# Cross-attention block followed by a top-2 capacity-limited mixture-of-experts layer

A Trainium2 kernel in raw Bass, and a series of changes to it. Each change is traced through the code, then its result is given.

The kernel handles 64 batch items as 32 pairs. Each round of 16 slots works on up to three pairs at once: `f` in cross-attention, `p` in output projection and routing, and `m` in the experts. The tensor block does all products and transposes in eight PSUM banks that are reused within a round. Scalar and vector move the results to SBUF as high and low parts, while gpsimd computes reciprocal square roots and adds up the expert outputs. Most hand-overs between engines go through a `Signal`, a semaphore whose `at(pair, k)` is the running count after step `k` of a pair and whose `before(pair)` is the count after all earlier pairs.

## The inputs

The reference program's inputs, by name, type and shape:

~~~text
x: float32 [64, 256, 256]
ctx_1024: float32 [64, 77, 256]
g_xattn: float32 [1]
g_ffn: float32 [1]
L0_xattn_Wq: float32 [256, 256]
L0_xattn_Wkv: float32 [256, 512]
L0_xattn_Wfc: float32 [256, 256]
L0_xattn_fc_b: float32 [256]
L0_xattn_qn_w: float32 [64]
L0_xattn_kn_w: float32 [64]
L0_ffn_Wr: float32 [8, 256]
L0_ffn_We: float32 [8, 256, 256]
~~~

## The kernel

This version passes the check below. Parts that the changes do not touch are left out, as marked.

~~~python
from contextlib import ExitStack
import concourse.bass as bass
from concourse import mybir
F32 = mybir.dt.float32
F32R = mybir.dt.float32r
BF16 = mybir.dt.bfloat16
ALU = mybir.AluOpType
ACT = mybir.ActivationFunctionType
AX = mybir.AxisListType
P = 128
B, LQ, D = 64, 256, 256
LK = 77
H, DH = 4, 64
E, TOPK = 8, 2
CAP = int(LQ * TOPK / E * 1.5) + 1
EPS = 1e-5
KC = D // P
BP = 2
PAIRS = B // BP
SUB = LQ // P
T = BP * SUB
TOK = T * P
HK = H * LK
SPLIT_TERMS = ((0, 0), (0, 1), (1, 0))
BIG = 3.0e38
class Pair:
    def __init__(self, j, c):
        self.n = 2 * j + c
        self.half = j + c // 2
        self.parity = c % 2
class Signal:
    def __init__(self, sem, per_pair, unit=1):
        self.sem, self.per_pair, self.unit = sem, per_pair, unit
    def at(self, pair, k=None):
        return (pair.n * self.per_pair + (self.per_pair if k is None else k)) * self.unit
    def before(self, pair, back=1):
        n = pair.n - (back - 1)
        if isinstance(n, int):
            n = max(n, 0)
        return n * (self.per_pair * self.unit)
def build(nc, x, ctx_in, g_xattn, g_ffn, Wq, Wkv, Wfc, fc_b, qn_w, kn_w, Wr, We, out):
    es = ExitStack()
    with es:
        def sb(name, shape, dt=F32):
            return es.enter_context(nc.sbuf_tensor(name, shape, dt))
        def bank(name):
            return es.enter_context(nc.psum_tensor(name, [P, 512], F32))
        def sem(name):
            return es.enter_context(nc.semaphore(name))
        def sig(name, per_pair, unit=1):
            return Signal(sem(name), per_pair, unit)
# ... lines 52 to 94 left out
        s_bias = sb("s_bias", [P, T, H])
        probs = sb("probs", [P, T, HK])
        p_sum = sb("p_sum", [P, T, H])
        p_inv = sb("p_inv", [P, T, H])
        pT = sb("pT", [LK, 2, BP, H, SUB, P], F32R)
        oT = sb("oT", [P, 2, KC, TOK], F32R)
# ... lines 101 to 116 left out
        both = sb("both", [P, T, E], BF16)
        gap = sb("gap", [P, T])
        egap = sb("egap", [P, T])
        den = sb("den", [P, T])
        w_top = sb("w_top", [P, 2, T])
        g_part = sb("g_part", [P, 2, T, E])
        g_all = sb("g_all", [P, T, E])
        gate = sb("gate", [P, 2, T, E])
        acc_v = sb("acc_v", [P, T, D])
        a_out = sb("a_out", [P, 2, E // 2, D])
        a_sum = sb("a_sum", [P, 2, D])
        y = sb("y", [P, T, D])
        bkA, bkB, bkC, bkD, bkE, bkF = (bank(f"bk{c}") for c in "ABCDEF")
        bkM = [bank("bkM0"), bank("bkM1")]
        cT_psum = bkE[:, 0:KC * BP * LK]
        kT_psum = bkD[:, 0:BP * KC * LK].rearrange("p (b m k) -> p b m k", b=BP, m=KC)
        ssq_ps = bkE[:, 0:T * H]
        lg_ps = bkC[:, 0:T * 2 * E].rearrange("p (t a e) -> p t a e", a=2, e=E)
        pos_ps = bkC[:, T * 2 * E:T * 3 * E]
        xT_bank = [bkA, bkB]
        q_bank = [bkA, bkB]
        kv_bank = [bkD, bkE]
        s_bank = [bkA, bkB, bkD, bkE]
        o_bank = [bkF, bkC]
        fc_bank = [bkA, bkB]
        x2T_bank = [bkF, bkC]
        w_in = sem("w_in")
        stage_in = [sem(f"stage_in{n}") for n in range(6)]
        stage_used = sem("stage_used")
        const_ready = sem("const_ready")
        tanh_ready = sem("tanh_ready")
        hi_ready = sem("hi_ready")
        setup_v = sem("setup_v")
        waits_alone = sem("waits_alone")
        x_in = [sem("x_in0"), sem("x_in1")]
        ctx_sem = [sem("ctx_in0"), sem("ctx_in1")]
# ... lines 153 to 170 left out
        k_r_done = sig("k_r_done", 1)
        kn_done = sig("kn_done", BP)
        kT_ps = sig("kT_ps", 1)
        k_hi = sig("k_hi", 2)
# ... lines 175 to 185 left out
        exp_done = sig("exp_done", T)
        p_inv_done = sig("p_inv_done", T)
        probs_done = sig("probs_done", T)
        pT_ps = sig("pT_ps", T)
        pT_hi = sig("pT_hi", T)
# ... lines 191 to 202 left out
        x2T_hi = sig("x2T_hi", KC)
        x2T_lo = sig("x2T_lo", KC)
        lg_done = sig("lg_done", 1)
        lg_lo_done = sig("lg_lo_done", 1)
        top2 = sig("top2", 14)
        egap_done = sig("egap_done", 1)
        GATE_STEPS = 8
        gate_chain = sig("gate_chain", GATE_STEPS)
        pos_done = sig("pos_done", 1)
        CH = T * E // 2
# ... lines 213 to 217 left out
        def chunked(a, n):
            return a.rearrange("p (k f) -> p k f", f=n)
# ... lines 220 to 228 left out
        FRONT_WEIGHTS = 4
        STAGE0_USERS = 3
        SLOTS = T * E // 2
        GAP_STEP, ROUTE_STEPS = 9, 14
        def v_heads(b):
            return kv_bank[b][0:LK, D:2 * D].rearrange("k (m j d) -> k m j d", m=KC, j=2)
        def vz_heads(part, b):
            return vz[:, part, b].rearrange("k m (c d) -> k m c d", d=DH)[:, :, 0:4:3, :]
        def product(out, pairs):
            terms = [(l[a], r[b]) for l, r in pairs for a, b in SPLIT_TERMS]
            for i, (l, r) in enumerate(terms):
                mm = nc.tensor.matmul(out, l, r, start=(i == 0), stop=(i == len(terms) - 1))
            return mm
        LOOPS = (PAIRS - 4) // 2
        def tile_before_last(m, t):
            other = y_done[(t + 2) % T]
            return other.before(m) if t < 2 else other.at(m)
# ... lines 246 to 256 left out
        def _(sp):
# ... lines 258 to 284 left out
            def store(pair, b):
                for t in range(b * SUB, (b + 1) * SUB):
                    sp.wait_ge(y_done[t].sem, y_done[t].at(pair))
                    sp.sem_inc(waits_alone, 1)
                sp.dma_start(out_v[pair.n][:, b], y[:, b * SUB:(b + 1) * SUB].rearrange("p s d -> p (s d)")
                             ).then_inc(y_out[b].sem, 16)
            def step(m, p, f, ahead):
                if ahead:
                    load(ahead)
                store(m, 0)
                store(m, 1)
            pipeline(sp, lambda: load(Pair(0, 2)), step)
            for b in range(BP):
                sp.wait_ge(y_out[b].sem, 16 * PAIRS)
        @block.gpsimd
        def _(pool):
            pool.memset(ident[:], 0.0).then_inc(const_ready, 1)
            pool.memset(before[:], 1.0).then_inc(const_ready, 1)
            pool.memset(upto[:], 1.0).then_inc(const_ready, 1)
            pool.memset(minus_half[:], -0.5).then_inc(const_ready, 1)
            for e in range(E):
                pool.memset(first_weight[:, e:e + 1], float(E - e)).then_inc(const_ready, 1)
            pool.wait_ge(const_ready, 4 + E)
            pool.affine_select(out=ident[:], in_=ident[:], compare_op=ALU.not_equal, fill=1.0, base=0,
                               pattern=[[-1, P]], channel_multiplier=1).then_inc(const_ready, 1)
            pool.affine_select(out=before[:], in_=before[:], compare_op=ALU.is_gt, fill=0.0, base=0,
                               pattern=[[1, P]], channel_multiplier=-1).then_inc(const_ready, 1)
            pool.affine_select(out=upto[:], in_=upto[:], compare_op=ALU.is_ge, fill=0.0, base=0,
                               pattern=[[1, P]], channel_multiplier=-1).then_inc(const_ready, 1)
            def pow_m_half(dst, src, n, parts):
                return nc.gpsimd.tensor_tensor(dst, src, minus_half[0:parts, 0:n], ALU.pow)
            def ln1(f):
                pool.wait_ge(var1_done.sem, var1_done.at(f))
                pool.wait_ge(xn1_done.sem, xn1_done.before(f))
                pow_m_half(rstd1[:], ve1[:], T, P).then_inc(rstd1_done.sem, 1)
            def make_xb(f, t):
                pool.wait_ge(x1_done.sem, x1_done.before(f))
                nc.gpsimd.tensor_tensor(xb[:, t], x_sb[:, f.parity, t], bias_g[:], ALU.add
                                        ).then_inc(xb_done.sem, 1)
            def ln2(p):
                pool.wait_ge(var2_done.sem, var2_done.at(p))
                pool.wait_ge(xn2_done.sem, xn2_done.before(p))
                pow_m_half(rstd2[:], ve2[:], T, P).then_inc(rstd2_done.sem, 1)
            def k_rsqrt(f):
                pool.wait_ge(k_ss_done.sem, k_ss_done.at(f))
                pow_m_half(k_r[:], k_ve[:], BP * H, LK).then_inc(k_r_done.sem, 1)
            def q_rsqrt(f):
                pool.wait_ge(q_ve_done.sem, q_ve_done.at(f))
                pow_m_half(q_r[:].rearrange("p t h -> p (t h)"), q_ve[:], T * H, P
                           ).then_inc(q_r_done.sem, 1)
            def normalise(f, t):
                pool.wait_ge(p_inv_done.sem, p_inv_done.at(f, t + 1))
                pr = probs[:, t].rearrange("p (h k) -> p h k", k=LK)
                nc.gpsimd.tensor_tensor(pr, pr, p_inv[:, t].unsqueeze(2).to_broadcast([P, H, LK]), ALU.mult
                                        ).then_inc(probs_done.sem, 1)
            def finish_tile(m, t):
                o, a = a_out[:, t % 2], a_sum[:, t % 2]
                for i in range(1, 4):
                    if i == 1:
                        pool.wait_ge(a_ready.sem, a_ready.at(m, 2 * t + 1))
                        pool.wait_ge(y_done[(t + 2) % T].sem, tile_before_last(m, t))
                    else:
                        pool.wait_ge(a_ready.sem, a_ready.at(m, 2 * t + 2))
                        pool.wait_ge(a_summed.sem, a_summed.at(m, 3 * t + i - 1))
                    nc.gpsimd.tensor_tensor(a, o[:, 0] if i == 1 else a, o[:, i], ALU.add
                                            ).then_inc(a_summed.sem, 1)
                pool.wait_ge(v_added.sem, v_added.at(m, 4 * (t + 1)))
                pool.wait_ge(a_summed.sem, a_summed.at(m, 3 * t + 3))
                pool.wait_ge(y_out[t // SUB].sem, y_out[t // SUB].before(m))
                nc.gpsimd.tensor_tensor(y[:, t], a, acc_v[:, t], ALU.add).then_inc(y_done[t].sem, 1)
            pool.wait_ge(setup_v, 2)
            def slots(m, p, f):
                if f:
                    ln1(f)
                if p:
                    ln2(p)
                if f:
                    k_rsqrt(f)
                if m:
                    finish_tile(m, 0)
                if f:
                    make_xb(f, 0)
                    make_xb(f, 1)
                    q_rsqrt(f)
                if m:
                    finish_tile(m, 1)
                if f:
                    make_xb(f, 2)
                    make_xb(f, 3)
                    for t in range(T):
                        normalise(f, t)
                if m:
                    finish_tile(m, 2)
                    finish_tile(m, 3)
            def fill():
                slots(None, None, Pair(0, 0))
                slots(None, Pair(0, 0), Pair(0, 1))
            def step(m, p, f, ahead):
                slots(m, p, f)
            pipeline(pool, fill, step)
        @block.scalar
        def _(act):
            act.wait_ge(w_in, 16 * 7)
            nc.scalar.activation(tanh_g[:], tanh_g[:], ACT.Tanh).then_inc(tanh_ready, 1)
            act.wait_ge(tanh_ready, 1)
            for n, (view, src, scale, w) in enumerate(weights):
                act.wait_ge(stage_in[n], 16 * (KC if src.shape[-1] == E else 1))
                if scale is None:
# ... lines 393 to 395 left out
            def copy(dst, src, **kw):
                return nc.scalar.activation(dst, src, ACT.Copy, **kw)
            def ln1(f):
                act.wait_ge(shift1_done.sem, shift1_done.at(f))
                act.wait_ge(xT_ps.sem, xT_ps.before(f))
                for t in range(T):
                    nc.scalar.activation(xn1[:, t], x_sb[:, f.parity, t], ACT.Identity,
                                         scale=rstd1[:, t:t + 1], bias=shift1[:, t:t + 1]
                                         ).then_inc(xn1_done.sem, 1)
# ... lines 405 to 411 left out
            def ctx_hi(f):
                act.wait_ge(cT_ps.sem, cT_ps.at(f))
                act.wait_ge(kv_ps.sem, kv_ps.before(f))
                copy(cT[:, 0], cT_psum.rearrange("p (k c) -> p k c", k=KC)).then_inc(cT_hi.sem, 1)
            def xT_part(f, k):
                act.wait_ge(xT_ps.sem, xT_ps.at(f, k + 1))
                act.wait_ge(q_ps.sem, q_ps.before(f))
                copy(xT[:, 0, k], xT_bank[k][:]).then_inc(xT_hi.sem, 1)
# ... lines 420 to 432 left out
            def k_part(f):
                act.wait_ge(kT_ps.sem, kT_ps.at(f))
                act.wait_ge(s_ps.sem, s_ps.before(f))
                for j in range(2):
                    h = slice(j * DH, (j + 1) * DH)
                    copy(kd[h, 0, :, :, j], kT_psum[h], scale=qk_w[h, 2:3]).then_inc(k_hi.sem, 1)
            def exps(f, t):
                act.wait_ge(s_bias_done.sem, s_bias_done.at(f, t + 1))
                if t == 0:
                    act.wait_ge(pT_ps.sem, pT_ps.before(f))
                for h in range(H):
                    ins = nc.scalar.activation(probs[:, t, h * LK:(h + 1) * LK],
                                               s_bank[t][:, h * LK:(h + 1) * LK], ACT.Exp,
                                               scale=q_r[:, t, h:h + 1], bias=s_bias[:, t, h:h + 1],
                                               accum_out=p_sum[:, t, h:h + 1])
                ins.then_inc(exp_done.sem, 1)
            def pT_part(f, t):
                act.wait_ge(pT_ps.sem, pT_ps.at(f, t + 1))
                act.wait_ge(o_ps.sem, o_ps.before(f))
                copy(pT[:, 0, t // SUB, :, t % SUB], s_bank[t][0:LK, :].rearrange("k (h q) -> k h q", h=H)
                     ).then_inc(pT_hi.sem, 1)
            def o_part(f, m):
                act.wait_ge(o_ps.sem, o_ps.at(f, m + 1))
                act.wait_ge(fc_ps.sem, fc_ps.before(f))
                copy(oT[:, 0, m], o_bank[m][:]).then_inc(o_hi.sem, 1)
            def x2T_part(p, k):
                act.wait_ge(x2T_ps.sem, x2T_ps.at(p, k + 1))
                act.wait_ge(moe_ps.sem, moe_ps.before(p, 2))
                act.wait_ge(lg_done.sem, lg_done.before(p, 2))
                copy(x2T[:, p.parity, 0, k], x2T_bank[k][:]).then_inc(x2T_hi.sem, 1)
            def router_exp(p):
                act.wait_ge(top2.sem, top2.at(p, GAP_STEP))
                act.wait_ge(gate_chain.sem, gate_chain.before(p))
                nc.scalar.activation(egap[:], gap[:], ACT.Exp).then_inc(egap_done.sem, 1)
            def experts(m, c):
                t = c // (E // 2)
                act.wait_ge(moe_ps.sem, moe_ps.at(m, c + 1))
                act.wait_ge(gate_chain.sem, gate_chain.at(m))
                act.wait_ge(y_done[(t + 2) % T].sem, tile_before_last(m, t))
                for i in range(2):
                    e = 2 * (c % (E // 2)) + i
                    ins = nc.scalar.activation(a_out[:, t % 2, (e // 4) * 2 + i],
                                               bkM[1][:, i * D:(i + 1) * D], ACT.Copy,
                                               scale=gate[:, m.parity, t, e:e + 1])
                ins.then_inc(a_ready.sem, 1)
            def slot(k, m, p, f):
                if k == 0 and p:
                    o_part(p, 1)
                if k == 1 and f:
                    ctx_hi(f)
                if k == 2 and f:
                    ln1(f)
                if k == 3 and f:
                    kv(f, 0)
                if k == 4 and f:
                    xT_part(f, 0)
                    xT_part(f, 1)
                    kv(f, 1)
                if k == 5 and p:
                    ln2(p)
                if k == 6 and f:
                    q(f, 0)
                if k == 7 and f:
                    q(f, 1)
                if k == 7 and p:
                    x2T_part(p, 0)
                    x2T_part(p, 1)
                if k == 8 and f:
                    k_part(f)
                if k == 9 and f:
                    exps(f, 0)
                if k == 10 and f:
                    exps(f, 1)
                    exps(f, 2)
                if k == 11 and f:
                    exps(f, 3)
                if k == 13 and f:
                    pT_part(f, 0)
                    pT_part(f, 1)
                if k == 13 and p:
                    router_exp(p)
                if k == 14 and f:
                    pT_part(f, 2)
                    pT_part(f, 3)
                if k == 15 and f:
                    o_part(f, 0)
                if m and k % 2:
                    experts(m, k)
            def fill():
                for f, p in ((Pair(0, 0), None), (Pair(0, 1), Pair(0, 0))):
                    for k in range(SLOTS):
                        slot(k, None, p, f)
            def step(m, p, f, ahead):
                for k in range(SLOTS):
                    slot(k, m, p, f)
            pipeline(act, fill, step)
        @block.vector
        def _(dve):
            dve.memset(kd[:].bitcast(F32).rearrange("p a b c d e -> p (a b c d e)"), 0.0).then_inc(setup_v, 1)
            dve.wait_ge(tanh_ready, 1)
            nc.vector.tensor_scalar(bias_g[:], bias_bc[:], tanh_g[:, 0:1], None, ALU.mult).then_inc(setup_v, 1)
            dve.memset(vz[:].bitcast(F32).rearrange("p a b c d -> p (a b c d)"), 0.0).then_inc(setup_v, 1)
            nc.vector.scalar_tensor_tensor(out=qk_w[:, 2:3], in0=qk_w[:, 0:1], scalar=float(DH) ** -0.5,
                                           in1=qk_w[:, 1:2], op0=ALU.mult, op1=ALU.mult).then_inc(setup_v, 1)
            dve.memset(head_ones[:], 0.0).then_inc(setup_v, 1)
            dve.wait_ge(setup_v, 5)
            for j in range(2):
                dve.memset(head_ones[j * DH:(j + 1) * DH, j:j + 1], 1.0).then_inc(setup_v, 1)
            for n, (view, _, scale, w) in enumerate(weights):
# ... lines 542 to 545 left out
                else:
                    nc.vector.scalar_tensor_tensor(out=w[:, 1], in0=view, scalar=scale,
                                                   in1=w[:, 0].bitcast(F32), op0=ALU.mult,
                                                   op1=ALU.subtract).then_inc(stage_used, 1)
            def lo(dst, src, hi):
                return nc.vector.tensor_tensor(dst, src, hi.bitcast(F32), ALU.subtract)
# ... lines 552 to 561 left out
            def ln1(f):
                dve.wait_ge(x_in[f.parity], 16 * f.half + 16)
                dve.wait_ge(xn1_done.sem, xn1_done.before(f))
                layernorm_stats(f, x_sb[:, f.parity], stats1, mv1, ve1, stats1_done, var1_done, range(T))
            def shift(mv, rstd, dst):
                return nc.vector.scalar_tensor_tensor(out=dst, in0=mv[:, :, 0], scalar=-1.0, in1=rstd[:],
                                                      op0=ALU.mult, op1=ALU.mult)
            def ln1_shift(f):
                dve.wait_ge(rstd1_done.sem, rstd1_done.at(f))
                shift(mv1, rstd1, shift1[:]).then_inc(shift1_done.sem, 1)
            def ln2_shift(p):
                dve.wait_ge(rstd2_done.sem, rstd2_done.at(p))
                shift(mv2, rstd2, shift2[:]).then_inc(shift2_done.sem, 1)
# ... lines 575 to 586 left out
            def ctx_lo(f):
                dve.wait_ge(cT_hi.sem, cT_hi.at(f))
                lo(cT[:, 1], cT_psum.rearrange("p (k c) -> p k c", k=KC), cT[:, 0]).then_inc(cT_lo.sem, 1)
            def xT_part(f, k):
                dve.wait_ge(xT_hi.sem, xT_hi.at(f, k + 1))
                lo(xT[:, 1, k], xT_bank[k][:], xT[:, 0, k]).then_inc(xT_lo.sem, 1)
            def kv(f, b):
# ... lines 594 to 598 left out
                if b == BP - 1:
                    dve.wait_ge(k_ss_done.sem, k_ss_done.at(f, BP))
                    nc.vector.tensor_scalar(k_ve[:], k_ss[:], 1.0 / DH, EPS, ALU.mult, ALU.add
                                            ).then_inc(k_ss_done.sem, 1)
            def k_scale(f):
                dve.wait_ge(k_r_done.sem, k_r_done.at(f))
                for b in range(BP):
                    nc.vector.tensor_tensor(
                        kn[:, b].rearrange("k (h d) -> k h d", d=DH),
                        kv_bank[b][0:LK, 0:D].rearrange("k (h d) -> k h d", d=DH),
                        k_r[:, b * H:(b + 1) * H].unsqueeze(2).to_broadcast([LK, H, DH]), ALU.mult
                    ).then_inc(kn_done.sem, 1)
            def k_part(f):
                for j in range(2):
                    dve.wait_ge(k_hi.sem, k_hi.at(f, j + 1))
                    h = slice(j * DH, (j + 1) * DH)
                    nc.vector.scalar_tensor_tensor(out=kd[h, 1, :, :, j], in0=kT_psum[h], scalar=qk_w[h, 2:3],
                                                   in1=kd[h, 0, :, :, j].bitcast(F32), op0=ALU.mult,
                                                   op1=ALU.subtract).then_inc(k_lo.sem, 1)
            def q(f, m):
                dve.wait_ge(q_hi.sem, q_hi.at(f, m + 1))
                lo(qT[:, 1, m], q_bank[m][:], qT[:, 0, m]).then_inc(q_lo.sem, 1)
            def q_mean(f):
                dve.wait_ge(ssq_done.sem, ssq_done.at(f))
                dve.wait_ge(q_r_done.sem, q_r_done.before(f))
                nc.vector.tensor_scalar(q_ve[:], ssq_ps, 1.0 / DH, EPS, ALU.mult, ALU.add
                                        ).then_inc(q_ve_done.sem, 1)
            def row_max(f, t):
                dve.wait_ge(s_ps.sem, s_ps.at(f, t + 1))
                dve.wait_ge(exp_done.sem, exp_done.before(f))
                nc.vector.tensor_reduce(s_max[:, t], s_bank[t][:, 0:HK].rearrange("p (h k) -> p h k", k=LK),
                                        AX.X, ALU.max).then_inc(s_max_done.sem, 1)
                dve.wait_ge(s_max_done.sem, s_max_done.at(f, t + 1))
                dve.wait_ge(q_r_done.sem, q_r_done.at(f))
                nc.vector.scalar_tensor_tensor(out=s_bias[:, t], in0=s_max[:, t], scalar=-1.0, in1=q_r[:, t],
                                               op0=ALU.mult, op1=ALU.mult).then_inc(s_bias_done.sem, 1)
            def inverse(f, t):
                dve.wait_ge(exp_done.sem, exp_done.at(f, t + 1))
                nc.vector.reciprocal(p_inv[:, t], p_sum[:, t]).then_inc(p_inv_done.sem, 1)
            def pT_part(f, t):
                dve.wait_ge(pT_hi.sem, pT_hi.at(f, t + 1))
                lo(pT[:, 1, t // SUB, :, t % SUB], s_bank[t][0:LK, :].rearrange("k (h q) -> k h q", h=H),
                   pT[:, 0, t // SUB, :, t % SUB]).then_inc(pT_lo.sem, 1)
            def o_part(f, m):
                dve.wait_ge(o_hi.sem, o_hi.at(f, m + 1))
                lo(oT[:, 1, m], o_bank[m][:], oT[:, 0, m]).then_inc(o_lo.sem, 1)
            def x2T_part(p, k):
                dve.wait_ge(x2T_hi.sem, x2T_hi.at(p, k + 1))
                lo(x2T[:, p.parity, 1, k], x2T_bank[k][:], x2T[:, p.parity, 0, k]).then_inc(x2T_lo.sem, 1)
            def route(p):
                n = [0]
                def after(k):
                    dve.wait_ge(top2.sem, top2.at(p, k))
                def did(ins):
                    n[0] += 1
                    ins.then_inc(top2.sem, 1)
                    return n[0]
                def bc(a):
                    return a.unsqueeze(2).to_broadcast([P, T, E])
                weight = first_weight[:].unsqueeze(1).to_broadcast([P, T, E])
                dve.wait_ge(lg_done.sem, lg_done.at(p))
                dve.wait_ge(gate_chain.sem, gate_chain.before(p))
                dve.wait_ge(pos_done.sem, pos_done.before(p))
                nc.vector.tensor_copy(lg_lo[:], lg_ps[:, :, 1]).then_inc(lg_lo_done.sem, 1)
                dve.wait_ge(lg_lo_done.sem, lg_lo_done.at(p))
                k = did(nc.vector.tensor_tensor(lg[:], lg_ps[:, :, 0], lg_lo[:], ALU.add))
                cur = lg
                for i in range(TOPK):
                    after(k)
                    k = did(nc.vector.tensor_reduce(top[:, i], cur[:], AX.X, ALU.max))
                    after(k)
                    if i == 1:
                        gap_at = did(nc.vector.tensor_tensor(gap[:], top[:, 1], top[:, 0], ALU.subtract))
                        assert gap_at == GAP_STEP
                    k = did(nc.vector.tensor_tensor(eq[:], cur[:], bc(top[:, i]), ALU.is_ge))
                    after(k)
                    k = did(nc.vector.tensor_tensor(rank[:], eq[:], weight, ALU.mult))
                    after(k)
                    k = did(nc.vector.tensor_reduce(first[:], rank[:], AX.X, ALU.max))
                    after(k)
                    k = did(nc.vector.tensor_tensor(mask[:, i], rank[:], bc(first[:]), ALU.is_equal))
                    after(k)
                    if i == 0:
                        k = did(nc.vector.scalar_tensor_tensor(out=lg2[:], in0=mask[:, 0], scalar=-BIG,
                                                               in1=lg[:], op0=ALU.mult, op1=ALU.add))
                        cur = lg2
                did(nc.vector.tensor_tensor(both[:], mask[:, 0], mask[:, 1], ALU.add))
                assert n[0] == ROUTE_STEPS, n[0]
            def gates(p):
                def did(ins):
                    ins.then_inc(gate_chain.sem, 1)
                def bc(a):
                    return a.unsqueeze(2).to_broadcast([P, T, E])
                dve.wait_ge(egap_done.sem, egap_done.at(p))
                did(nc.vector.tensor_scalar(den[:], egap[:], 1.0, None, ALU.add))
                dve.wait_ge(gate_chain.sem, gate_chain.at(p, 1))
                did(nc.vector.reciprocal(w_top[:, 0], den[:]))
                dve.wait_ge(gate_chain.sem, gate_chain.at(p, 2))
                did(nc.vector.tensor_tensor(w_top[:, 1], w_top[:, 0], egap[:], ALU.mult))
                did(nc.vector.tensor_tensor(g_part[:, 0], mask[:, 0], bc(w_top[:, 0]), ALU.mult))
                dve.wait_ge(gate_chain.sem, gate_chain.at(p, 3))
                did(nc.vector.tensor_tensor(g_part[:, 1], mask[:, 1], bc(w_top[:, 1]), ALU.mult))
                dve.wait_ge(gate_chain.sem, gate_chain.at(p, 5))
                did(nc.vector.tensor_tensor(g_all[:], g_part[:, 0], g_part[:, 1], ALU.add))
                dve.wait_ge(gate_chain.sem, gate_chain.at(p, 6))
                dve.wait_ge(pos_done.sem, pos_done.at(p))
                dve.wait_ge(v_added.sem, v_added.before(p, 2))
                dve.wait_ge(a_ready.sem, a_ready.before(p, 2))
                for b in range(BP):
                    did(nc.vector.scalar_tensor_tensor(
                        out=gate[:, p.parity, b * SUB:(b + 1) * SUB],
                        in0=pos_ps.rearrange("p (s b e) -> p b s e", s=SUB, b=BP)[:, b], scalar=float(CAP),
                        in1=g_all[:, b * SUB:(b + 1) * SUB], op0=ALU.is_lt, op1=ALU.mult))
            def experts(m, c):
                t, ep = c // (E // 2), c % (E // 2)
                dve.wait_ge(moe_ps.sem, moe_ps.at(m, c + 1))
                for i in range(2):
                    e = 2 * ep + i
                    if e == 0:
                        dve.wait_ge(gate_chain.sem, gate_chain.at(m))
                        dve.wait_ge(x1_done.sem, x1_done.at(m))
                        dve.wait_ge(y_done[t].sem, y_done[t].before(m))
                        src = x1[:, m.parity, t]
                    else:
                        dve.wait_ge(v_added.sem, v_added.at(m, c + i))
                        src = acc_v[:, t]
                    nc.vector.scalar_tensor_tensor(out=acc_v[:, t], in0=bkM[0][:, i * D:(i + 1) * D],
                                                   scalar=gate[:, m.parity, t, e:e + 1], in1=src,
                                                   op0=ALU.mult, op1=ALU.add).then_inc(v_added.sem, 1)
            def slot(k, m, p, f):
                if k == 0 and p:
                    o_part(p, 1)
                if k == 0 and f:
                    ln1(f)
                if k == 1 and f:
                    ctx_lo(f)
                if k == 1 and p:
                    residual(p, 0)
                if k == 1 and f:
                    ln1_shift(f)
                if k == 2 and p:
                    residual(p, 1)
                if k == 3 and f:
                    kv(f, 0)
                if k == 4 and p:
                    ln2_shift(p)
                if k == 4 and f:
                    xT_part(f, 0)
                    xT_part(f, 1)
                    kv(f, 1)
                if k == 6 and f:
                    k_scale(f)
                    q(f, 0)
                if k == 7 and f:
                    q(f, 1)
                if k == 7 and p:
                    x2T_part(p, 0)
                    x2T_part(p, 1)
                if k == 8 and f:
                    q_mean(f)
                    k_part(f)
                if k == 9 and f:
                    row_max(f, 0)
                    row_max(f, 1)
                    row_max(f, 2)
                    row_max(f, 3)
                if k == 11 and f:
                    inverse(f, 0)
                    inverse(f, 1)
                if k == 11 and p:
                    route(p)
                if k == 12 and f:
                    inverse(f, 2)
                    inverse(f, 3)
                if k == 13 and f:
                    pT_part(f, 0)
                    pT_part(f, 1)
                if k == 14 and f:
                    pT_part(f, 2)
                    pT_part(f, 3)
                if k == 14 and p:
                    gates(p)
                if k == 15 and f:
                    o_part(f, 0)
                if m and k % 2 == 0:
                    experts(m, k)
            def fill():
                for f, p in ((Pair(0, 0), None), (Pair(0, 1), Pair(0, 0))):
                    for k in range(SLOTS):
                        slot(k, None, p, f)
            def step(m, p, f, ahead):
                for k in range(SLOTS):
                    slot(k, m, p, f)
            pipeline(dve, fill, step)
        @block.tensor
        def _(pe):
            pe.wait_ge(const_ready, 4 + E + 3)
            pe.wait_ge(setup_v, 7)
            pe.wait_ge(stage_used, FRONT_WEIGHTS)
            def moe(m, c):
                t, ep = c // (E // 2), c % (E // 2)
                if c == 0:
                    pe.wait_ge(stage_used, len(weights))
                    pe.wait_ge(x2T_lo.sem, x2T_lo.at(m))
                if c % 2 == 0:
                    pe.wait_ge(v_added.sem, v_added.at(m, c))
# ... lines 805 to 834 left out
            def kv(f, b):
                pe.wait_ge(cT_lo.sem, cT_lo.at(f))
                product(kv_bank[b][0:LK, :], [
                    ([cT[:, a, k, b * LK:(b + 1) * LK] for a in range(2)],
                     [wkv[:, a, k] for a in range(2)]) for k in range(KC)]).then_inc(kv_ps.sem, 1)
            def q(f, m):
                pe.wait_ge(xT_lo.sem, xT_lo.at(f))
                product(q_bank[m][:], [
                    ([wq[:, a, k, m * P:(m + 1) * P] for a in range(2)],
                     [xT[:, a, k] for a in range(2)]) for k in range(KC)]).then_inc(q_ps.sem, 1)
            def k_transpose(f):
                pe.wait_ge(kn_done.sem, kn_done.at(f))
                for b in range(BP):
                    for m in range(KC):
                        tr = pe.transpose(kT_psum[:, b, m], kn[:, b, m * P:(m + 1) * P], ident[0:LK, 0:LK])
                tr.then_inc(kT_ps.sem, 1)
            def q_squares(f):
                pe.wait_ge(q_sq_done.sem, q_sq_done.at(f))
                pe.wait_ge(kn_done.sem, kn_done.at(f))
                for t in range(T):
                    for m in range(KC):
                        c0 = t * H + m * 2
                        mm = pe.matmul(ssq_ps[:, c0:c0 + 2], q_sq[:, m, t * P:(t + 1) * P], head_ones[:],
                                       start=True, stop=True)
                mm.then_inc(ssq_done.sem, 1)
            def scores(f, t):
                pe.wait_ge(k_lo.sem, k_lo.at(f))
                pe.wait_ge(q_lo.sem, q_lo.at(f))
                if t == T - 1:
                    pe.wait_ge(q_ve_done.sem, q_ve_done.at(f))
                for m in range(KC):
                    mm = product(s_bank[t][:, m * 2 * LK:(m + 1) * 2 * LK], [
                        ([qT[:, a, m, t * P:(t + 1) * P] for a in range(2)],
                         [kd[:, a, t // SUB, m].rearrange("p j k -> p (j k)") for a in range(2)])])
                mm.then_inc(s_ps.sem, 1)
            def p_transpose(f, t):
                pe.wait_ge(probs_done.sem, probs_done.at(f, t + 1))
                for h in range(H):
                    tr = pe.transpose(s_bank[t][0:LK, h * P:(h + 1) * P], probs[:, t, h * LK:(h + 1) * LK],
                                      ident[:])
                tr.then_inc(pT_ps.sem, 1)
            def attend(f, m, p):
                pe.wait_ge(v_lo.sem, v_lo.at(f))
                if m == 0 and p:
                    pe.wait_ge(x2T_lo.sem, x2T_lo.at(p))
                if m == 1 and p:
                    pe.wait_ge(gate_chain.sem, gate_chain.at(p))
                for b in range(BP):
                    if m == 0:
                        pe.wait_ge(pT_lo.sem, pT_lo.at(f, SUB * (b + 1)))
                    mm = product(o_bank[m][:, b * LQ:(b + 1) * LQ], [
                        ([vz[:, a, b, m, j * P:(j + 1) * P] for a in range(2)],
                         [pT[:, a, b, 2 * m + j].rearrange("k s q -> k (s q)") for a in range(2)])
                        for j in range(2)])
                mm.then_inc(o_ps.sem, 1)
            def x2_transpose(p, k):
                pe.wait_ge(xn2_done.sem, xn2_done.at(p))
                pe.wait_ge(o_lo.sem, o_lo.at(p))
                for t in range(T):
                    tr = pe.transpose(x2T_bank[k][:, t * P:(t + 1) * P], xn2[:, t, k * P:(k + 1) * P],
                                      ident[:])
                tr.then_inc(x2T_ps.sem, 1)
            def logits(p):
                pe.wait_ge(x2T_lo.sem, x2T_lo.at(p))
                for t in range(T):
                    for k in range(KC):
                        for a in range(2):
                            mm = pe.matmul(lg_ps[:, t].rearrange("p a e -> p (a e)"),
                                           x2T[:, p.parity, a, k, t * P:(t + 1) * P],
                                           wr[:, k].rearrange("p a e -> p (a e)"),
                                           start=(k == 0 and a == 0), stop=(k == KC - 1 and a == 1))
                mm.then_inc(lg_done.sem, 1)
            def positions(p):
                pe.wait_ge(top2.sem, top2.at(p))
                mk = both[:].rearrange("p (b s) e -> p s b e", s=SUB)
                pe.matmul(pos_ps[:, 0:BP * E], before[:], mk[:, 0], start=True, stop=False)
                pe.matmul(pos_ps[:, 0:BP * E], before[:], mk[:, 1], start=False, stop=True)
                pe.matmul(pos_ps[:, BP * E:], upto[:], mk[:, 0], start=True, stop=False)
                pe.matmul(pos_ps[:, BP * E:], before[:], mk[:, 1], start=False, stop=True).then_inc(pos_done.sem, 1)
            def slot(k, m, p, f):
                if m:
                    moe(m, k)
                if k == 0 and p:
                    fc(p, 0)
                if k == 0 and f:
                    ctx_transpose(f)
                if k == 1 and p:
                    fc(p, 1)
                if k == 2 and f:
                    kv(f, 0)
                if k == 3 and f:
                    kv(f, 1)
                    x_transpose(f)
                if k == 5 and f:
                    q(f, 0)
                if k == 6 and f:
                    q(f, 1)
                if k == 6 and p:
                    x2_transpose(p, 0)
                    x2_transpose(p, 1)
                if k == 7 and f:
                    q_squares(f)
                    k_transpose(f)
                if k == 8 and p:
                    logits(p)
                if k == 8 and f:
                    scores(f, 0)
                    scores(f, 1)
                if k == 9 and f:
                    scores(f, 2)
                    scores(f, 3)
                if k == 12 and f:
                    p_transpose(f, 0)
                    p_transpose(f, 1)
                if k == 13 and f:
                    p_transpose(f, 2)
                    p_transpose(f, 3)
                if k == 13 and p:
                    positions(p)
                if k == 14 and f:
                    attend(f, 0, p)
                if k == 15 and f:
                    attend(f, 1, p)
            def fill():
                for f, p in ((Pair(0, 0), None), (Pair(0, 1), Pair(0, 0))):
                    for k in range(SLOTS):
                        slot(k, None, p, f)
            def step(m, p, f, ahead):
                for k in range(SLOTS):
                    slot(k, m, p, f)
            pipeline(pe, fill, step)
INPUTS = ["x", "ctx_1024", "g_xattn", "g_ffn", "L0_xattn_Wq", "L0_xattn_Wkv", "L0_xattn_Wfc",
          "L0_xattn_fc_b", "L0_xattn_qn_w", "L0_xattn_kn_w", "L0_ffn_Wr", "L0_ffn_We"]
def kernel(**inputs):
    import numpy as np
    import concourse.bacc as bacc
    from concourse.bass_utils import run_bass_kernel_spmd
    nc = bacc.Bacc("TRN2", target_bir_lowering=False, num_devices=1)
    arrays, args = {}, []
    for name in INPUTS:
        a = np.ascontiguousarray(inputs[name])
        arrays[f"in_{name}"] = a
        args.append(nc.dram_tensor(f"in_{name}", a.shape, mybir.dt.from_np(a.dtype), kind="ExternalInput").ap())
    out = nc.dram_tensor("out", (B, LQ, D), F32, kind="ExternalOutput").ap()
# ... lines 979 to 982 left out
~~~

## The check

Each version is built for the chip and then run in the instruction-level simulator with its race detector on. The run must end, and the outputs must be finite and agree with the reference within bounds. A version can fail by a data race (a PSUM bank conflict among them), a semaphore race, a deadlock, NaN or inf, wrong values, a read of memory that it has not written, or a refusal by the build. The simulator fills memory that was never written with NaN and refuses most reads of bytes that still belong to an earlier tile.

## Change 1, to the kernel above

~~~diff
--- before.py
+++ after.py
@@ -506,11 +506,11 @@
                     exps(f, 2)
                 if k == 11 and f:
                     exps(f, 3)
+                if k == 12 and p:
+                    router_exp(p)
                 if k == 13 and f:
                     pT_part(f, 0)
                     pT_part(f, 1)
-                if k == 13 and p:
-                    router_exp(p)
                 if k == 14 and f:
                     pT_part(f, 2)
                     pT_part(f, 3)
@@ -773,11 +773,11 @@
                 if k == 13 and f:
                     pT_part(f, 0)
                     pT_part(f, 1)
+                if k == 13 and p:
+                    gates(p)
                 if k == 14 and f:
                     pT_part(f, 2)
                     pT_part(f, 3)
-                if k == 14 and p:
-                    gates(p)
                 if k == 15 and f:
                     o_part(f, 0)
                 if m and k % 2 == 0:
@@ -876,8 +876,6 @@
             def attend(f, m, p):
                 pe.wait_ge(v_lo.sem, v_lo.at(f))
                 if m == 0 and p:
-                    pe.wait_ge(x2T_lo.sem, x2T_lo.at(p))
-                if m == 1 and p:
                     pe.wait_ge(gate_chain.sem, gate_chain.at(p))
                 for b in range(BP):
                     if m == 0:
@@ -946,11 +944,11 @@
                 if k == 12 and f:
                     p_transpose(f, 0)
                     p_transpose(f, 1)
+                if k == 12 and p:
+                    positions(p)
                 if k == 13 and f:
                     p_transpose(f, 2)
                     p_transpose(f, 3)
-                if k == 13 and p:
-                    positions(p)
                 if k == 14 and f:
                     attend(f, 0, p)
                 if k == 15 and f:
~~~

The change moves router_exp and positions to slot 12 and gates to slot 13, and makes attend wait on gate_chain at m == 0 instead of x2T_lo there and gate_chain at m == 1. Two things are to be checked: whether gate_chain.at(p) orders all reads of x2T_bank and pos_ps before attend writes o_bank, and whether every wait in the new slot order can be met.

`x2T_bank` and `o_bank` are both `[bkF, bkC]`; `lg_ps` and `pos_ps` lie in bkC. `logits(p)`, slot 8 of the tensor block, already waits `x2T_lo.at(p)`, whose two `lo` passes each follow scalar's copy through `x2T_hi`. The `lg_ps` reads end with step 1 of `top2`; `gates` needs `egap_done.at(p)`, which follows step 9. `gates` raises `gate_chain` eight times, and steps 7 and 8 read `pos_ps`. The wait for `gate_chain.at(p)`, 8(n+1), at `m == 0` therefore stands behind all these reads, and the `m == 1` write to bkC is issued behind it.

`route(p)` in vector's slot 11 needs slot 8's `lg_done`. It feeds `router_exp(p)` and `positions(p)` in slot 12. `positions(p)` follows `p_transpose(f, 1)`, whose `inverse(f, 1)` precedes `route(p)`. `gates(p)` in slot 13 follows two `pT_part` calls that need slot 12's transposes and scalar's slot 13 copies. `attend(f, 0, p)` in slot 14 needs slot 13's `gates` and vector's slot 14 `pT_part`, fed by slot 13's transposes. Each wait is met.

Verdict: it passes the check.

Result: the version passed the check.

## Change 2, on top of change 1

~~~diff
--- before.py
+++ after.py
@@ -131,8 +131,8 @@
         cT_psum = bkE[:, 0:KC * BP * LK]
         kT_psum = bkD[:, 0:BP * KC * LK].rearrange("p (b m k) -> p b m k", b=BP, m=KC)
         ssq_ps = bkE[:, 0:T * H]
-        lg_ps = bkC[:, 0:T * 2 * E].rearrange("p (t a e) -> p t a e", a=2, e=E)
-        pos_ps = bkC[:, T * 2 * E:T * 3 * E]
+        lg_ps = bkF[:, 0:T * 2 * E].rearrange("p (t a e) -> p t a e", a=2, e=E)
+        pos_ps = bkF[:, T * 2 * E:T * 3 * E]
         xT_bank = [bkA, bkB]
         q_bank = [bkA, bkB]
         kv_bank = [bkD, bkE]
@@ -371,8 +371,6 @@
                 if f:
                     make_xb(f, 2)
                     make_xb(f, 3)
-                    for t in range(T):
-                        normalise(f, t)
                 if m:
                     finish_tile(m, 2)
                     finish_tile(m, 3)
@@ -476,8 +474,6 @@
                                                scale=gate[:, m.parity, t, e:e + 1])
                 ins.then_inc(a_ready.sem, 1)
             def slot(k, m, p, f):
-                if k == 0 and p:
-                    o_part(p, 1)
                 if k == 1 and f:
                     ctx_hi(f)
                 if k == 2 and f:
@@ -501,21 +497,23 @@
                     k_part(f)
                 if k == 9 and f:
                     exps(f, 0)
+                if k == 10 and p:
+                    router_exp(p)
                 if k == 10 and f:
                     exps(f, 1)
                     exps(f, 2)
                 if k == 11 and f:
                     exps(f, 3)
-                if k == 12 and p:
-                    router_exp(p)
-                if k == 13 and f:
+                if k == 12 and f:
                     pT_part(f, 0)
                     pT_part(f, 1)
-                if k == 14 and f:
+                if k == 13 and f:
                     pT_part(f, 2)
                     pT_part(f, 3)
+                if k == 14 and f:
+                    o_part(f, 0)
                 if k == 15 and f:
-                    o_part(f, 0)
+                    o_part(f, 1)
                 if m and k % 2:
                     experts(m, k)
             def fill():
@@ -632,9 +630,13 @@
                 dve.wait_ge(q_r_done.sem, q_r_done.at(f))
                 nc.vector.scalar_tensor_tensor(out=s_bias[:, t], in0=s_max[:, t], scalar=-1.0, in1=q_r[:, t],
                                                op0=ALU.mult, op1=ALU.mult).then_inc(s_bias_done.sem, 1)
-            def inverse(f, t):
+            def normalise(f, t):
                 dve.wait_ge(exp_done.sem, exp_done.at(f, t + 1))
                 nc.vector.reciprocal(p_inv[:, t], p_sum[:, t]).then_inc(p_inv_done.sem, 1)
+                dve.wait_ge(p_inv_done.sem, p_inv_done.at(f, t + 1))
+                pr = probs[:, t].rearrange("p (h k) -> p h k", k=LK)
+                nc.vector.tensor_tensor(pr, pr, p_inv[:, t].unsqueeze(2).to_broadcast([P, H, LK]), ALU.mult
+                                        ).then_inc(probs_done.sem, 1)
             def pT_part(f, t):
                 dve.wait_ge(pT_hi.sem, pT_hi.at(f, t + 1))
                 lo(pT[:, 1, t // SUB, :, t % SUB], s_bank[t][0:LK, :].rearrange("k (h q) -> k h q", h=H),
@@ -726,8 +728,6 @@
                                                    scalar=gate[:, m.parity, t, e:e + 1], in1=src,
                                                    op0=ALU.mult, op1=ALU.add).then_inc(v_added.sem, 1)
             def slot(k, m, p, f):
-                if k == 0 and p:
-                    o_part(p, 1)
                 if k == 0 and f:
                     ln1(f)
                 if k == 1 and f:
@@ -759,27 +759,30 @@
                     k_part(f)
                 if k == 9 and f:
                     row_max(f, 0)
+                if k == 9 and p:
+                    route(p)
+                if k == 9 and f:
                     row_max(f, 1)
+                if k == 10 and f:
                     row_max(f, 2)
                     row_max(f, 3)
+                    normalise(f, 0)
                 if k == 11 and f:
-                    inverse(f, 0)
-                    inverse(f, 1)
+                    normalise(f, 1)
                 if k == 11 and p:
-                    route(p)
+                    gates(p)
                 if k == 12 and f:
-                    inverse(f, 2)
-                    inverse(f, 3)
-                if k == 13 and f:
+                    normalise(f, 2)
+                    normalise(f, 3)
                     pT_part(f, 0)
                     pT_part(f, 1)
-                if k == 13 and p:
-                    gates(p)
-                if k == 14 and f:
+                if k == 13 and f:
                     pT_part(f, 2)
                     pT_part(f, 3)
+                if k == 14 and f:
+                    o_part(f, 0)
                 if k == 15 and f:
-                    o_part(f, 0)
+                    o_part(f, 1)
                 if m and k % 2 == 0:
                     experts(m, k)
             def fill():
@@ -937,21 +940,21 @@
                     logits(p)
                 if k == 8 and f:
                     scores(f, 0)
+                if k == 9 and f:
                     scores(f, 1)
-                if k == 9 and f:
                     scores(f, 2)
                     scores(f, 3)
-                if k == 12 and f:
+                if k == 10 and p:
+                    positions(p)
+                if k == 11 and f:
                     p_transpose(f, 0)
                     p_transpose(f, 1)
-                if k == 12 and p:
-                    positions(p)
-                if k == 13 and f:
+                if k == 12 and f:
                     p_transpose(f, 2)
                     p_transpose(f, 3)
+                if k == 13 and f:
+                    attend(f, 0, p)
                 if k == 14 and f:
-                    attend(f, 0, p)
-                if k == 15 and f:
                     attend(f, 1, p)
             def fill():
                 for f, p in ((Pair(0, 0), None), (Pair(0, 1), Pair(0, 0))):
~~~

The change places lg_ps and pos_ps in bkF, moves normalise from gpsimd to vector, and issues routing, transposes, attend and o_part in earlier slots. Two things are to be checked: whether every use of bkF by x2T_bank, lg_ps, pos_ps and o_bank is ordered against the next, and whether the waits among route, router_exp, exps, normalise and p_transpose form no cycle.

The uses of bkF run `x2T_bank[0]`, `lg_ps`, `pos_ps`, `o_bank[0]`. `logits(p)` waits `x2T_lo.at(p)`, behind both readers of the transposed rows. `positions(p)` waits `top2.at(p)`, count 14, and the `lg_ps` reads end with step 1. `gates` reads `pos_ps` behind `pos_done.at(p)`, raised by the last of four matmuls; matmuls complete in program order, as the Trainium skill's "TensorE: Matmul & The Clock Gate" states. `attend(f, 0, p)` waits `gate_chain.at(p)`, whose steps 7 and 8 are those reads. The next `x2_transpose` waits `o_lo.at(p)`, behind `o_part`. Each hand-over is ordered.

In vector's slot 9, `row_max(f, 0)` and `route(p)` need slot 8's `scores(f, 0)` and `logits(p)`. Scalar's `router_exp(p)` in slot 10 needs step 9 of that route, and `exps(f, 1)` needs slot 9's `row_max(f, 1)`. `normalise(f, 0)` in slot 10 needs only slot 9's `exps(f, 0)`. The other three, in slots 11 and 12, need slots 10 and 11. `p_transpose` in slots 11 and 12 needs only these. Every edge runs forward.

Verdict: it passes the check.

Result: the version passed the check.

## Change 3, on top of change 1

~~~diff
--- before.py
+++ after.py
@@ -131,8 +131,8 @@
         cT_psum = bkE[:, 0:KC * BP * LK]
         kT_psum = bkD[:, 0:BP * KC * LK].rearrange("p (b m k) -> p b m k", b=BP, m=KC)
         ssq_ps = bkE[:, 0:T * H]
-        lg_ps = bkC[:, 0:T * 2 * E].rearrange("p (t a e) -> p t a e", a=2, e=E)
-        pos_ps = bkC[:, T * 2 * E:T * 3 * E]
+        lg_ps = bkF[:, 0:T * 2 * E].rearrange("p (t a e) -> p t a e", a=2, e=E)
+        pos_ps = bkF[:, T * 2 * E:T * 3 * E]
         xT_bank = [bkA, bkB]
         q_bank = [bkA, bkB]
         kv_bank = [bkD, bkE]
@@ -503,11 +503,12 @@
                     exps(f, 0)
                 if k == 10 and f:
                     exps(f, 1)
+                if k == 10 and p:
+                    router_exp(p)
+                if k == 10 and f:
                     exps(f, 2)
                 if k == 11 and f:
                     exps(f, 3)
-                if k == 12 and p:
-                    router_exp(p)
                 if k == 13 and f:
                     pT_part(f, 0)
                     pT_part(f, 1)
@@ -760,21 +761,22 @@
                 if k == 9 and f:
                     row_max(f, 0)
                     row_max(f, 1)
+                if k == 9 and p:
+                    route(p)
+                if k == 10 and f:
                     row_max(f, 2)
                     row_max(f, 3)
+                    inverse(f, 0)
                 if k == 11 and f:
-                    inverse(f, 0)
                     inverse(f, 1)
-                if k == 11 and p:
-                    route(p)
+                    inverse(f, 2)
                 if k == 12 and f:
-                    inverse(f, 2)
                     inverse(f, 3)
+                if k == 12 and p:
+                    gates(p)
                 if k == 13 and f:
                     pT_part(f, 0)
                     pT_part(f, 1)
-                if k == 13 and p:
-                    gates(p)
                 if k == 14 and f:
                     pT_part(f, 2)
                     pT_part(f, 3)
@@ -941,14 +943,16 @@
                 if k == 9 and f:
                     scores(f, 2)
                     scores(f, 3)
+                if k == 11 and p:
+                    positions(p)
                 if k == 12 and f:
                     p_transpose(f, 0)
                     p_transpose(f, 1)
-                if k == 12 and p:
-                    positions(p)
                 if k == 13 and f:
                     p_transpose(f, 2)
                     p_transpose(f, 3)
+                if k == 13 and p:
+                    positions(p)
                 if k == 14 and f:
                     attend(f, 0, p)
                 if k == 15 and f:
~~~

The change places lg_ps and pos_ps in bkF, issues route, router_exp, gates and some inverse calls earlier and two row_max calls later, and calls positions(p) in slots 11 and 13. Two things are to be checked: whether pos_done rises per pair by the count its waiters assume, and whether every write of pos_ps is ordered against the reads of it in gates.

`pos_done = sig("pos_done", 1)` allots one increment per pair. `positions` raises it on its last matmul, and the calls in slots 11 and 13 raise it by 2. `gates` waits `pos_done.at(p)`, which is n+1. For pair 0 that is 1, the slot 11 call alone. From pair 1 on, the 2n increments of earlier pairs already reach n+1.

The slot 13 call rewrites `pos_ps` in bkF. Its one wait, `top2.at(p)`, was met before the slot 11 call ran. Ahead of it on the tensor block is `p_transpose(f, 3)`, which waits `probs_done.at(f, 4)`; that leads back through gpsimd's `normalise` to `inverse(f, 3)`, which vector issues before `gates(p)`. So in pair 0 the second set of four matmuls can be released while `gates` still has `pos_ps` to read in steps 7 and 8, and a count of 1 says nothing about that set. Tensor writes and vector reads meet in bkF unordered. The Trainium skill's "PSUM — Partial Sum Buffer" makes that a collision even with equal values. Pair 0 breaks before the surplus count matters in pair 1.

Verdict: it fails with a data race.

Result: the version failed with a data race.

~~~text
PsumBankConflict: PSUM bank conflict (core 0): DVE READ(bkF) and the earlier PE WRITE(bkF) both use PSUM bank 5, partitions 0-31, and nothing orders them: the earlier instruction is PE instruction #256 and engine DVE is only synchronized with PE instructions through #236. Two engines may not access one 2048-byte PSUM bank within the same 32-partition quadrant at the same time, reads included and whether or not their bytes overlap (here partitions 0-127 on PE and 0-127 on DVE): the bank is one single-ported RAM per partition and the hardware does not arbitrate. On trn2 the NEFF runs to completion and NRT reports TRAINIUM_NC_ERROR_TYPE_PSUM_COLLISION (NRT_EXEC_COMPLETED_WITH_ERR, code 1004), a colliding read can return corrupted data and a colliding Activation or DVE write is mostly dropped; measured for every pairing of a PE write, an Activation read or write and a DVE read or write in one block, clean across quadrants and across banks. Order the two with a semaphore wait, or put them on different banks. (neuron-cc's scheduler fences such pairs, in a pass concourse does not run; Tile serializes the accesses to each PSUM bank.)
[cut]
~~~

## Change 4, on top of change 1

~~~diff
--- before.py
+++ after.py
@@ -131,8 +131,8 @@
         cT_psum = bkE[:, 0:KC * BP * LK]
         kT_psum = bkD[:, 0:BP * KC * LK].rearrange("p (b m k) -> p b m k", b=BP, m=KC)
         ssq_ps = bkE[:, 0:T * H]
-        lg_ps = bkC[:, 0:T * 2 * E].rearrange("p (t a e) -> p t a e", a=2, e=E)
-        pos_ps = bkC[:, T * 2 * E:T * 3 * E]
+        lg_ps = bkF[:, 0:T * 2 * E].rearrange("p (t a e) -> p t a e", a=2, e=E)
+        pos_ps = bkF[:, T * 2 * E:T * 3 * E]
         xT_bank = [bkA, bkB]
         q_bank = [bkA, bkB]
         kv_bank = [bkD, bkE]
@@ -511,6 +511,8 @@
                 if k == 13 and f:
                     pT_part(f, 0)
                     pT_part(f, 1)
+                if k == 13 and p:
+                    router_exp(p)
                 if k == 14 and f:
                     pT_part(f, 2)
                     pT_part(f, 3)
~~~

The change places lg_ps and pos_ps in bkF instead of bkC and adds a call of router_exp(p) in slot 13 of the scalar block beside the one in slot 12. Two things are to be checked: whether reads of pos_ps finish before attend(f, 0, p) writes bkF, and whether egap_done's count and egap's writes agree with what gates waits for and reads.

`pos_ps` is now in bkF, the bank of `o_bank[0]`, and `gates` reads it in its seventh and eighth steps. `attend` at `m == 0` waits `gate_chain.at(p)`, which is 8(n+1), so both reads precede its write of bkF. This place holds.

`egap_done = sig("egap_done", 1)` allots one increment per pair, and two calls of `router_exp(p)` give 2 and write `egap` twice. For pair 0 the second call waits `top2.at(p, GAP_STEP)` and `gate_chain.before(p)`, which is 0; neither count depends on the first call. Between them scalar waits `pT_ps.at(f, 2)`, which leads back through `probs_done` and `p_inv_done` to `exp_done.at(f, 2)`. That covers scalar's work up to `exps(f, 1)`, while the first `router_exp(p)` was issued after `exps(f, 3)`. Issue order is not completion, so the two writes of `egap` race.

Both write the exponential of the same `gap`, so on a chip this pair of writes alone leaves correct bits. The surplus count is a second fault: it releases `gates` early only from pair 1, after this race.

Verdict: it fails with a data race.

Result: the version failed with a data race.

~~~text
RaceCondition: Single-core race (core 0)
WRITE(egap) without proper synchronization with prior op WRITE(egap) which is Activation instruction #86, but this WRITE is only synchronized with Activation instructions through #77.
Prior Instruction I-1065 : ACT Activation wait:S[gate_chain]>=0 out=[dt.float32@egap_set:[[4, 128], [1, 4]]] in=[dt.float32@gap_set:[[4, 128], [1, 4]], 0, 1, 0] func=ActivationFunctionType.Exp  update:S[egap_done]++1
Current Instruction I-1074 : ACT Activation wait:S[gate_chain]>=0 out=[dt.float32@egap_set:[[4, 128], [1, 4]]] in=[dt.float32@gap_set:[[4, 128], [1, 4]], 0, 1, 0] func=ActivationFunctionType.Exp  update:S[egap_done]++1
~~~

## Change 5, on top of change 2

~~~diff
--- before.py
+++ after.py
@@ -332,11 +332,6 @@
                 pool.wait_ge(q_ve_done.sem, q_ve_done.at(f))
                 pow_m_half(q_r[:].rearrange("p t h -> p (t h)"), q_ve[:], T * H, P
                            ).then_inc(q_r_done.sem, 1)
-            def normalise(f, t):
-                pool.wait_ge(p_inv_done.sem, p_inv_done.at(f, t + 1))
-                pr = probs[:, t].rearrange("p (h k) -> p h k", k=LK)
-                nc.gpsimd.tensor_tensor(pr, pr, p_inv[:, t].unsqueeze(2).to_broadcast([P, H, LK]), ALU.mult
-                                        ).then_inc(probs_done.sem, 1)
             def finish_tile(m, t):
                 o, a = a_out[:, t % 2], a_sum[:, t % 2]
                 for i in range(1, 4):
@@ -474,6 +469,8 @@
                                                scale=gate[:, m.parity, t, e:e + 1])
                 ins.then_inc(a_ready.sem, 1)
             def slot(k, m, p, f):
+                if k == 0 and p:
+                    o_part(p, 1)
                 if k == 1 and f:
                     ctx_hi(f)
                 if k == 2 and f:
@@ -504,16 +501,14 @@
                     exps(f, 2)
                 if k == 11 and f:
                     exps(f, 3)
-                if k == 12 and f:
+                if k == 13 and f:
                     pT_part(f, 0)
                     pT_part(f, 1)
-                if k == 13 and f:
+                if k == 14 and f:
                     pT_part(f, 2)
                     pT_part(f, 3)
-                if k == 14 and f:
+                if k == 15 and f:
                     o_part(f, 0)
-                if k == 15 and f:
-                    o_part(f, 1)
                 if m and k % 2:
                     experts(m, k)
             def fill():
@@ -728,6 +723,8 @@
                                                    scalar=gate[:, m.parity, t, e:e + 1], in1=src,
                                                    op0=ALU.mult, op1=ALU.add).then_inc(v_added.sem, 1)
             def slot(k, m, p, f):
+                if k == 0 and p:
+                    o_part(p, 1)
                 if k == 0 and f:
                     ln1(f)
                 if k == 1 and f:
@@ -774,15 +771,14 @@
                 if k == 12 and f:
                     normalise(f, 2)
                     normalise(f, 3)
+                if k == 13 and f:
                     pT_part(f, 0)
                     pT_part(f, 1)
-                if k == 13 and f:
+                if k == 14 and f:
                     pT_part(f, 2)
                     pT_part(f, 3)
-                if k == 14 and f:
+                if k == 15 and f:
                     o_part(f, 0)
-                if k == 15 and f:
-                    o_part(f, 1)
                 if m and k % 2 == 0:
                     experts(m, k)
             def fill():
@@ -879,6 +875,8 @@
             def attend(f, m, p):
                 pe.wait_ge(v_lo.sem, v_lo.at(f))
                 if m == 0 and p:
+                    pe.wait_ge(x2T_lo.sem, x2T_lo.at(p))
+                if m == 1 and p:
                     pe.wait_ge(gate_chain.sem, gate_chain.at(p))
                 for b in range(BP):
                     if m == 0:
@@ -946,15 +944,15 @@
                     scores(f, 3)
                 if k == 10 and p:
                     positions(p)
-                if k == 11 and f:
+                if k == 12 and f:
                     p_transpose(f, 0)
                     p_transpose(f, 1)
-                if k == 12 and f:
+                if k == 13 and f:
                     p_transpose(f, 2)
                     p_transpose(f, 3)
-                if k == 13 and f:
+                if k == 14 and f:
                     attend(f, 0, p)
-                if k == 14 and f:
+                if k == 15 and f:
                     attend(f, 1, p)
             def fill():
                 for f, p in ((Pair(0, 0), None), (Pair(0, 1), Pair(0, 0))):
~~~

The change deletes gpsimd's normalise, issues p_transpose, pT_part, attend and o_part one slot later, and makes attend wait on x2T_lo at m == 0 and gate_chain at m == 1. Two things are to be checked: whether attend's waits at m == 0 order gates's reads of pos_ps before writes to bkF, and whether o_part(p, 1) reads bkC before x2_transpose(p, 1) writes it.

`pos_ps` is in bkF, which `attend(f, 0, p)` overwrites. At `m == 0` it waits `x2T_lo.at(p)`, which precedes `logits(p)` and says nothing of `gates`. Before the first product it also waits `pT_lo.at(f, 2)`, raised by vector's `pT_part(f, 1)` in slot 13. Vector issues `gates(p)` in slot 11. Between its last read of `pos_ps` and `pT_part(f, 1)` stand at least the four operations of `normalise(f, 2)` and `normalise(f, 3)`, then `pT_part(f, 0)`. Vector's queue is strict FIFO, and `pT_lo` is raised by a later vector operation, so the `pos_ps` reads are finished when `pT_lo` rises. The order holds through `pT_lo`.

In slot 0, `o_part(p, 1)` reads bkC twice: scalar's copy behind `o_ps.at(p, 2)`, then vector's subtraction behind `o_hi.at(p, 2)`, which raises `o_lo`. `x2_transpose(p, 1)` in slot 6 waits `o_lo.at(p)`, the pair's full count, so both reads precede its write. The `gate_chain.at(p)` wait at `m == 1`, slot 15, needs only slot 11's `gates`.

Verdict: it passes the check.

Result: the version passed the check.
